# Patch attention tokens, text fusion, self-attention and routed expert feed-forward layers

A Trainium2 kernel in raw Bass, and a series of changes to it. Each change is traced through the code, then its result is given.

The kernel works through C = 4 pairs of images, and tensors such as `h` hold each image of a pair on one half of the 128 partitions. The PE, ScalarE and VectorE all walk `STRETCH`, whose entries (step, d, k) run for pair `at + d`, so that patch pooling of a later pair, self-attention of the current pair and the feed-forward of the previous pair interleave. GpSimd builds `sel`, the routed expert weights plus `wsI`, one group at a time from `route`. Eight PSUM banks are divided among the stages, with `bF` and `bG` serving the second layer norm, the setup product and the feed-forward. Semaphores, most of them counting upwards over the pairs, order the hand-overs between engines.

## The inputs

The reference program's inputs, by name, type and shape:

~~~text
x: float32 [8, 64, 64, 64]
txt: float32 [8, 128, 64]
L0_tok_Wq: float32 [64, 64]
L0_tok_bq: float32 [64]
L0_tok_Wk: float32 [64, 64]
L0_tok_bk: float32 [64]
L0_tok_Wv: float32 [64, 64]
L0_tok_bv: float32 [64]
L0_tok_Wo: float32 [64, 64]
L0_tok_bo: float32 [64]
L0_attn_Wq: float32 [64, 64]
L0_attn_bq: float32 [64]
L0_attn_Wk: float32 [64, 64]
L0_attn_bk: float32 [64]
L0_attn_Wv: float32 [64, 64]
L0_attn_bv: float32 [64]
L0_attn_beta: float32 [2]
L0_ffn_route_id: int32 [64]
L0_ffn_Wi: float32 [128, 64]
L0_ffn_bi: float32 [128]
L0_ffn_Wr: float32 [2, 16, 128, 128]
L0_ffn_br: float32 [2, 16, 128]
L0_ffn_Ws: float32 [2, 1, 128, 128]
L0_ffn_bs: float32 [2, 1, 128]
L0_ffn_Wo: float32 [64, 128]
L0_ffn_bo: float32 [64]
~~~

## The kernel

This version passes the check below.

~~~python
from contextlib import ExitStack
import concourse.bass as bass
from concourse import mybir
F32 = mybir.dt.float32
I32 = mybir.dt.int32
ALU = mybir.AluOpType
ACT = mybir.ActivationFunctionType
AX = mybir.AxisListType.X
P = 128
D = 64
NH, DH = 8, 8
B = 8
C = B // 2
G = 64
PIX = 64
QUART = 16
GP = 32
SLICE = 8
SLOT = 2 * NH
COLT = 32
TXT = 128
T = G + TXT
TT = T // 2
QT_N = T // D
HID = 128
NE = 16
NL = 2
RG = B * T // 64
GC = 2 * T // RG
LN_EPS = 1e-5
def _columns(parts):
    at, out = 0, {}
    for name, n in parts:
        out[name] = (at, n)
        at += n
    return out, at
EARLY, EARLY_N = _columns([("wqT", P), ("wk", P), ("bk", P), ("bq", 1), ("bv", 1), ("bo", 1), ("head", NH), ("mask", NH)])
MID, MID_N = _columns([
    ("ident", P), ("wv_head", NH * COLT), ("toT", P), ("center", P), ("mean", P), ("wqT", P), ("wkT", P), ("wvT", P), ("bq", 1),
    ("bk", 1), ("bv", 1), ("wiT", P), ("bi", 1), ("woT", D), ("bo", 1), ("brs", NL * HID), ("expert", 1),
    ("shared", 1), ("beta", 2), ("wsT", NL * HID)])
def early_fusion_kernel(nc: bass.Bass, x_ch, x_px, txt, early_d, mid_d, cos_d, wrT_d, route_d, out):
    with ExitStack() as ctx:
        def sb(name, shape, dt=F32):
            return ctx.enter_context(nc.sbuf_tensor(name, shape, dt))
        def sem(name):
            return ctx.enter_context(nc.semaphore(name))
        xch = sb("xch", [P, 3, G * PIX])
        xpx = sb("xpx", [P, 2, G // 2, P])
        early = sb("early", [P, EARLY_N])
        mid = sb("mid", [P, MID_N])
        cos = sb("cos", [P, 2, QT_N, T])
        wrT = sb("wrT", [P, NE, NL, HID])
        sel = sb("sel", [P, 2, GC, NL, HID])
        wsI = sb("wsI", [P, NL, HID])
        route = sb("route", [P, 64], I32)
        onehot = sb("onehot", [P, 64])
        biasg = sb("biasg", [P, NL, 64])
        epsc = sb("epsc", [P, 1])
        cosb = sb("cosb", [P, QT_N, T])
        qsum = sb("qsum", [P, 2, G])
        qm = sb("qm", [P, 2, G])
        qp = sb("qp", [P, G])
        qph = sb("qph", [P, G, NH])
        R = sb("R", [P, 2, G, COLT])
        ck = sb("ck", [P, G])
        cc = sb("cc", [P, 2, 8])
        mx = sb("mx", [P, 8])
        sh = sb("sh", [P, 8])
        nsh = sb("nsh", [P, 8])
        bqs = sb("bqs", [P, 1])
        E = sb("E", [P, 8, PIX])
        den = sb("den", [P, 8])
        rden = sb("rden", [P, 8])
        AT = sb("AT", [P, G // 2, COLT])
        zc = sb("zc", [P, 8, P])
        Z = sb("Z", [P, G, NH])
        ctxv = sb("ctxv", [P, G])
        h = sb("h", [P, C, T])
        h2 = sb("h2", [P, 2, T])
        sq = sb("sq", [P, 2, T])
        lv = sb("lv", [P, 2, T])
        rstd = sb("rstd", [P, 2, T])
        xn = sb("xn", [P, 2, T])
        QT = sb("QT", [P, T])
        KT = sb("KT", [P, T])
        V = sb("V", [TT, 2, P])
        Pr = sb("Pr", [P, QT_N, T])
        nmx = sb("nmx", [P, QT_N])
        pden = sb("pden", [P, QT_N])
        prden = sb("prden", [P, QT_N])
        PT = sb("PT", [TT, QT_N, 2, P])
        hid = sb("hid", [P, NL + 1, 2, T + COLT - RG])
        yt = sb("yt", [P, 2, 2, HID])
        hpre = sb("hpre", [P, 2, GC // 2, RG])
        outT = sb("outT", [P, C, T])
        bank = [ctx.enter_context(nc.psum_tensor(f"bank{i}", [P, 512], F32)) for i in range(8)]
        bS, bR = bank[0], bank[1]
        bZ = [bank[2], bank[3]]
        bA, bB = bank[4], bank[5]
        bF, bG = bank[6], bank[7]
        x_ch_in = [[sem(f"x_ch_in{c}_{k}") for k in range(4)] for c in range(C)]
        x_px_in = [[sem(f"x_px_in{c}_{k}") for k in range(2)] for c in range(C)]
        txt_in = [sem(f"txt_in{c}") for c in range(C)]
        early_in, mid_in, cos_in, wr_in, route_in = (sem(n) for n in ("early_in", "mid_in", "cos_in", "wr_in", "route_in"))
        out_stored = [sem(f"out_stored{c}") for c in range(C)]
        dve_zeroed, pool_zeroed, onehot_ready, bias_part, cosb_ready, biasg_made, biasg_ready = (
            sem(n) for n in ("dve_zeroed", "pool_zeroed", "onehot_ready", "bias_part", "cosb_ready", "biasg_made", "biasg_ready"))
        wsi_ready, group_selected = (sem(n) for n in ("wsi_ready", "group_selected"))
        qsum_ready, q_ready, qp_made, qp_ready, qph_ready, c_made, r_ready, r_lo_copied, r_hi_copied, ck_masked, cc_ready = (
            sem(n) for n in ("qsum_ready", "q_ready", "qp_made", "qp_ready", "qph_ready", "c_made", "r_ready",
                             "r_lo_copied", "r_hi_copied", "ck_masked", "cc_ready"))
        scores_ready, mx_ready, sh_ready, nsh_ready, exp_ready, bqs_ready = (
            sem(n) for n in ("scores_ready", "mx_ready", "sh_ready", "nsh_ready", "exp_ready", "bqs_ready"))
        rden_ready, attn_ready, attnT_ready, at_lo_copied, at_hi_copied = (
            sem(n) for n in ("rden_ready", "attn_ready", "attnT_ready", "at_lo_copied", "at_hi_copied"))
        z_ready, zc_ready, zt_ready, z_lo_copied, z_hi_copied, ctx_ready, ctxv_ready, tok_ready, h_ready = (
            sem(n) for n in ("z_ready", "zc_ready", "zt_ready", "z_lo_copied", "z_hi_copied", "ctx_ready",
                             "ctxv_ready", "tok_ready", "h_ready"))
        xc_ready, sq_ready, var_ready, lv_ready, rstd_ready, xn_ready = (
            [sem(f"{n}{stage}") for stage in range(2)]
            for n in ("xc_ready", "sq_ready", "var_ready", "lv_ready", "rstd_ready", "xn_ready"))
        qk_ready, v_ready, qk_copied, v_copied, s_ready, biased, pexp_ready = (
            sem(n) for n in ("qk_ready", "v_ready", "qk_copied", "v_copied", "s_ready", "biased", "pexp_ready"))
        prden_ready, p_ready, pt_ready, pt0_copied, pt1_copied, pv_ready, h2_ready = (
            sem(n) for n in ("prden_ready", "p_ready", "pt_ready", "pt0_copied", "pt1_copied", "pv_ready", "h2_ready"))
        expand_ready, y_ready, yt_ready, ytt_ready, hpre_ready, hid_relued, wo_ready, out_ready = (
            sem(n) for n in ("expand_ready", "y_ready", "yt_ready", "ytt_ready", "hpre_ready", "hid_relued", "wo_ready", "out_ready"))
        def e(name, rows=slice(0, P)):
            at, n = EARLY[name]
            return early[rows, at:at + n]
        def m(name, rows=slice(0, P)):
            at, n = MID[name]
            return mid[rows, at:at + n]
        HALF = [slice(0, D), slice(D, P)]
        RELUS = 2 + 2 * NL
        INV = float(DH) ** -0.5
        brs = m("brs").rearrange("p (l n) -> p l n", l=NL)
        wsT = m("wsT").rearrange("p (l n) -> p l n", l=NL)
        wv_head = m("wv_head").rearrange("p (h n) -> p h n", h=NH)
        def att_scores(t):
            return [bB[:, 0:T], bB[:, T:2 * T], bA[:, 0:T]][t]
        def att_turned(t):
            return [bB[0:TT, 0:2 * P], bB[0:TT, 2 * P:], bA[0:TT, 0:2 * P]][t]
        def r_src(f, slot):
            return bR[:, 0:GP * NH].rearrange("p (m k s h) -> p m k s h", k=2, s=2, h=NH)[HALF[f], :, slot]
        def r_dst(c, k, f, slot):
            at = SLOT * slot + NH * f
            return R[:, c % 2, GP * k:GP * (k + 1)].rearrange("p (m k s) n -> p m k s n", k=2, s=2)[HALF[f], :, slot, :, at:at + NH]
        def at_src(sp):
            return bS[:].rearrange("p (g f h) -> p g f h", f=2, h=NH)[HALF[sp]]
        def at_dst(sp):
            return AT[:].rearrange("p g (f s h) -> p g f s h", f=2, s=2)[HALF[sp], :, :, sp]
        def zt_src(n, f):
            return bZ[n][:].rearrange("p (q k j f e) -> p q k j f e", q=2, k=2, j=4, f=2)[HALF[f], :, :, :, f]
        def zt_dst(n, f):
            return Z[:].rearrange("p (n q j k s) h -> p n q k j (s h)", n=2, q=2, j=4, k=2)[HALF[f], n]
        STRETCH = [
            ("scores", 1, 0), ("ln_center", 0, 0), ("ln_center", -1, 1), ("ln_square", 0, 0), ("ln_square", -1, 1),
            ("pool", 2, 0), ("scores", 1, 1), ("scores", 1, 2), ("ln_var", 0, 0), ("ln_var", -1, 1),
            ("ln_log", 0, 0), ("ln_rstd", 0, 0), ("ln_scale", 0, 0), ("ln_log", -1, 1), ("ln_rstd", -1, 1), ("ln_scale", -1, 1),
            ("scores", 1, 3), ("scores", 1, 4), ("scores", 1, 5), ("qk", 0, 0), ("v", 0, 0),
            ("qk_copy", 0, 0), ("v_copy", 0, 0), ("expand", -1, 0), ("expand", -1, 1), ("expand_relu", -1, 0), ("expand_relu", -1, 1), ("scores", 1, 6), ("scores", 1, 7),
            ("shift", 1, 0), ("exp", 1, 0), ("exp", 1, 1), ("attn_scores", 0, 0), ("attn_scores", 0, 1), ("attn_bias", 0, 0), ("attn_exp", 0, 0),
            ("attn_bias", 0, 1), ("attn_bias", 0, 2), ("attn_exp", 0, 1), ("attn_exp", 0, 2), ("setup", 1, 0), ("experts", -1, 0), ("experts", -1, 1), ("y_copy", -1, 0), ("y_copy", -1, 1),
            ("normalise", 1, 0), ("normalise", 1, 1), ("attn_norm", 0, 0), ("attn_norm", 0, 1), ("attn_norm", 0, 2), ("yturn", -1, 0), ("yturn", -1, 1), ("y_bias", -1, 0), ("y_bias", -1, 1), ("y_relu", -1, 0), ("y_relu", -1, 1),
            ("turn", 1, 0), ("turn", 1, 1),
            ("turn_copy", 1, 0), ("experts", -1, 2), ("experts", -1, 3), ("y_copy", -1, 2), ("y_copy", -1, 3), ("pool", 2, 1), ("pool", 2, 2), ("pool", 2, 3), ("mean", 2, 0), ("mean", 2, 1),
            ("attn_turn", 0, 0), ("attn_turn", 0, 1), ("attn_turn", 0, 2), ("attn_turn_copy", 0, 0), ("attn_turn_copy", 0, 1), ("z", 1, 0), ("z", 1, 1), ("z_copy", 1, 0),
            ("yturn", -1, 2), ("yturn", -1, 3), ("y_bias", -1, 2), ("y_bias", -1, 3), ("y_relu", -1, 2), ("y_relu", -1, 3), ("z", 1, 2), ("z", 1, 3), ("z_copy", 1, 1),
            ("attn_apply", 0, 0), ("attn_add", 0, 0), ("qp", 2, 0), ("qp_copy", 2, 0), ("qp_spread", 2, 0), ("r", 2, 0), ("r_copy", 2, 0), ("zturn", 1, 0), ("zturn_copy", 1, 0),
            ("project", -1, 0), ("project", -1, 1), ("output", -1, 0), ("output", -1, 1), ("zturn", 1, 1), ("zturn_copy", 1, 1), ("qp", 2, 1), ("qp_copy", 2, 1), ("qp_spread", 2, 1), ("r", 2, 1), ("r_copy", 2, 1),
            ("context", 1, 0), ("context_add", 1, 0), ("c", 2, 0), ("c_mask", 2, 0), ("c_pick", 2, 0), ("tokens", 1, 0), ("tokens_add", 1, 0)]
        ORDER = {"PE": STRETCH, "ACT": STRETCH, "DVE": STRETCH}
        SCHEDULE = {engine: [(step, at + d, k) for at in range(-2, C + 1) for step, d, k in order
                             if 0 <= at + d < C and (step != "setup" or at + d == 0)]
                    for engine, order in ORDER.items()}
        block = ctx.enter_context(nc.Block())
        @block.sync
        def _(sp):
            def load_ch(c):
                if c >= 3:
                    sp.wait_ge(scores_ready, c - 2)
                for k in range(4):
                    cols = slice(k * QUART * PIX, (k + 1) * QUART * PIX)
                    sp.dma_start(xch[:, c % 3, cols], x_ch[c, :, cols]).then_inc(x_ch_in[c][k], 16)
            def load_px(c):
                if c >= 2:
                    sp.wait_ge(z_ready, 2 * (c - 1))
                for k in range(2):
                    gp = slice(k * G // 4, (k + 1) * G // 4)
                    sp.dma_start(xpx[:, c % 2, gp, :], x_px[c, :, gp, :]).then_inc(x_px_in[c][k], 16)
            load_ch(0)
            sp.dma_start(route[:], route_d).then_inc(route_in, 16)
            sp.dma_start(mid[:], mid_d).then_inc(mid_in, 16)
            load_ch(1)
            load_px(0)
            sp.dma_start(cos[:], cos_d).then_inc(cos_in, 16)
            load_ch(2)
            load_px(1)
            for c in range(C):
                sp.dma_start(h[:, c, G:T], txt[c]).then_inc(txt_in[c], 16)
            sp.dma_start(wrT[:], wrT_d).then_inc(wr_in, 16)
            load_ch(3)
            load_px(2)
            load_px(3)
            for c in range(C):
                sp.wait_ge(out_ready, 2 * (c + 1))
                sp.dma_start(out[c], outT[:, c, :]).then_inc(out_stored[c], 16)
            for c in range(C):
                sp.wait_ge(out_stored[c], 16)
        @block.gpsimd
        def _(pool):
            pool.memset(R[:, 1], 0.0).then_inc(pool_zeroed, 1)
            pool.memset(AT[:], 0.0).then_inc(pool_zeroed, 1)
            pool.wait_ge(mid_in, 16)
            for l in range(NL):
                pool.tensor_tensor(wsI[:, l, :], wsT[:, l, :], m("ident"), ALU.add).then_inc(wsi_ready, 1)
            pool.wait_ge(wsi_ready, NL)
            pool.wait_ge(wr_in, 16)
            pool.wait_ge(route_in, 16)
            for c in range(C):
                if c >= 2:
                    pool.wait_ge(y_ready, 2 * NL * (c - 1))
                with pool.Fori(0, GC // 4) as b:
                    experts = [pool.value_load(route[0:1].rearrange("p (b i) -> p b i", i=4)[:, bass.ds(b + GC // 4 * c, 1), i],
                                               min_val=0, max_val=NE - 1) for i in range(4)]
                    for i, ex in enumerate(experts):
                        pool.tensor_tensor(sel[:, c % 2].rearrange("p (b i) l n -> p b i l n", i=4)[:, bass.ds(b, 1), i],
                                           wrT[:, bass.ds(ex, 1)], wsI[:].rearrange("p (o l) n -> p o l n", o=1),
                                           ALU.add).then_inc(group_selected, 1)
        @block.scalar
        def _(act):
            act.dma_start(early[:], early_d).then_inc(early_in, 16)
            act.preload_act_table_set("natural_log_exp_and_others")
            for step, c, k in SCHEDULE["ACT"]:
                if step == "r_copy":
                    act.wait_ge(r_ready, 2 * c + k + 1)
                    if c == 0:
                        act.wait_ge(dve_zeroed, 2)
                    if c == 1:
                        act.wait_ge(pool_zeroed, 1)
                    for slot in range(2):
                        act.activation(r_dst(c, k, 0, slot), r_src(0, slot), ACT.Copy).then_inc(r_lo_copied, 1)
                elif step == "exp":
                    act.wait_ge(nsh_ready, c + 1)
                    if c > 0:
                        act.wait_ge(attnT_ready, 2 * c)
                    for s in range(4 * k, 4 * k + 4):
                        act.activation(E[:, s, :], bS[:, PIX * s:PIX * (s + 1)], ACT.Exp, bias=nsh[:, s:s + 1],
                                       accum_out=den[:, s:s + 1]).then_inc(exp_ready, 1)
                elif step == "turn_copy":
                    act.wait_ge(attnT_ready, 2 * (c + 1))
                    if c == 0:
                        act.wait_ge(pool_zeroed, 2)
                    if c > 0:
                        act.wait_ge(z_ready, 2 * c)
                    act.activation(at_dst(0), at_src(0), ACT.Copy).then_inc(at_lo_copied, 1)
                elif step == "z_copy":
                    act.wait_ge(z_ready, 2 * c + k + 1)
                    if c > 0:
                        act.wait_ge(zt_ready, 2 * c)
                    act.activation(zc[:, 4 * k:4 * k + 4, :], bZ[k][:].rearrange("p (q n) -> p q n", q=4),
                                   ACT.Copy).then_inc(zc_ready, 1)
                elif step == "zturn_copy":
                    act.wait_ge(zt_ready, 2 * c + k + 1)
                    if c > 0:
                        act.wait_ge(ctx_ready, c)
                    for q in range(2):
                        act.activation(zt_dst(k, 0)[:, q], zt_src(k, 0)[:, q], ACT.Copy).then_inc(z_lo_copied, 1)
                elif step == "ln_square":
                    act.wait_ge(xc_ready[k], c + 1)
                    act.activation(sq[:, k], [bA, bF][k][:, 0:T], ACT.Square).then_inc(sq_ready[k], 1)
                elif step == "ln_log":
                    act.wait_ge(var_ready[k], c + 1)
                    if c == 0:
                        act.wait_ge(dve_zeroed, 1)
                    act.activation(lv[:, k], [bB, bG][k][:, 0:T], ACT.Ln, bias=epsc[:, 0:1]).then_inc(lv_ready[k], 1)
                elif step == "ln_rstd":
                    act.wait_ge(lv_ready[k], c + 1)
                    if c > 0:
                        act.wait_ge(xn_ready[k], c)
                    act.activation(rstd[:, k], lv[:, k], ACT.Exp, scale=-0.5).then_inc(rstd_ready[k], 1)
                elif step == "qk_copy":
                    act.wait_ge(qk_ready, c + 1)
                    if c == 0:
                        act.wait_ge(bqs_ready, 1)
                    act.activation(QT[:], bB[:, 0:T], ACT.Identity, bias=bqs[:, 0:1], scale=float(D) ** -0.5).then_inc(qk_copied, 1)
                    act.activation(KT[:], bB[:, T:2 * T], ACT.Identity, bias=m("bk")).then_inc(qk_copied, 1)
                elif step == "v_copy":
                    act.wait_ge(v_ready, c + 1)
                    act.activation(V[:], bA[0:TT, 0:2 * P].rearrange("p (a n) -> p a n", a=2),
                                   ACT.Copy).then_inc(v_copied, 1)
                elif step == "attn_exp":
                    act.wait_ge(biased, QT_N * c + k + 1)
                    act.activation(Pr[:, k, :], Pr[:, k, :], ACT.Exp, bias=nmx[:, k:k + 1], scale=-1.0,
                                   accum_out=pden[:, k:k + 1]).then_inc(pexp_ready, 1)
                elif step == "attn_turn_copy" and k == 0:
                    act.wait_ge(pt_ready, QT_N * c + 2)
                    act.activation(PT[:, 0:2], bB[0:TT].rearrange("p (a t q) -> p a t q", a=2, t=2),
                                   ACT.Copy).then_inc(pt0_copied, 1)
                elif step == "expand_relu":
                    act.wait_ge(expand_ready, 2 * c + k + 1)
                    act.activation(hid[:, 0, k, 0:T], [bF, bG][k][:, 0:T], ACT.Relu, bias=m("bi")).then_inc(hid_relued, 1)
                elif step == "y_copy":
                    l, f = k // 2, k % 2
                    act.wait_ge(y_ready, 2 * NL * c + k + 1)
                    if c + l > 0:
                        act.wait_ge(ytt_ready, 2 * NL * c + k - 1)
                    act.activation(yt[:, f], [bF, bG][f][:, 0:2 * P].rearrange("p (b n) -> p b n", b=2),
                                   ACT.Copy).then_inc(yt_ready, 1)
                elif step == "y_relu":
                    act.wait_ge(hpre_ready, 2 * NL * c + k + 1)
                    act.activation(hid[:, k // 2 + 1, k % 2, 0:T], hpre[:, k % 2].rearrange("p g n -> p (g n)"),
                                   ACT.Relu).then_inc(hid_relued, 1)
        @block.vector
        def _(dve):
            dve.memset(epsc[:], LN_EPS).then_inc(dve_zeroed, 1)
            dve.memset(R[:, 0], 0.0).then_inc(dve_zeroed, 1)
            dve.memset(hid[:, :, :, T:], 0.0).then_inc(dve_zeroed, 1)
            dve.wait_ge(early_in, 16)
            for step, c, k in SCHEDULE["DVE"]:
                if step == "pool":
                    dve.wait_ge(x_ch_in[c][k], 16)
                    dve.tensor_reduce(qsum[:, c % 2, QUART * k:QUART * (k + 1)],
                                      xch[:, c % 3, QUART * PIX * k:QUART * PIX * (k + 1)]
                                      .rearrange("p (g n) -> p g n", n=PIX), AX, ALU.add).then_inc(qsum_ready, 1)
                elif step == "mean":
                    dve.wait_ge(qsum_ready, 4 * c + 2 * (k + 1))
                    GS = slice(GP * k, GP * (k + 1))
                    dve.tensor_scalar(qm[:, c % 2, GS], qsum[:, c % 2, GS], 1.0 / PIX, None, ALU.mult).then_inc(q_ready, 1)
                elif step == "qp_copy":
                    dve.wait_ge(qp_made, 2 * c + k + 1)
                    if c > 0:
                        dve.wait_ge(c_made, c)
                    dve.tensor_scalar(qp[:, GP * k:GP * (k + 1)], bR[:, 0:GP], e("bq"), INV, ALU.add, ALU.mult).then_inc(qp_ready, 1)
                elif step == "qp_spread":
                    dve.wait_ge(qp_ready, 2 * c + k + 1)
                    if c > 0:
                        dve.wait_ge(r_ready, 2 * c)
                    dve.tensor_tensor(qph[:, GP * k:GP * (k + 1)],
                                      qp[:, GP * k:GP * (k + 1)].rearrange("p (g o) -> p g o", o=1).to_broadcast([P, GP, NH]),
                                      e("head").rearrange("p (o h) -> p o h", o=1).to_broadcast([P, GP, NH]),
                                      ALU.mult).then_inc(qph_ready, 1)
                elif step == "r_copy":
                    dve.wait_ge(r_ready, 2 * c + k + 1)
                    if c == 1:
                        dve.wait_ge(pool_zeroed, 1)
                    for slot in range(2):
                        dve.tensor_copy(r_dst(c, k, 1, slot), r_src(1, slot)).then_inc(r_hi_copied, 1)
                elif step == "c_mask":
                    dve.wait_ge(c_made, c + 1)
                    dve.tensor_tensor(ck[:].rearrange("p (q n s) -> p q n s", q=4, s=2),
                                      bR[:, 0:G].rearrange("p (q n s) -> p q n s", q=4, s=2),
                                      e("mask").rearrange("p (o n q) -> p o n q", o=1, q=1).to_broadcast([P, 4, NH, 2]),
                                      ALU.mult).then_inc(ck_masked, 1)
                elif step == "c_pick":
                    dve.wait_ge(ck_masked, c + 1)
                    dve.tensor_reduce(cc[:, c % 2].rearrange("p (q s) -> p q s", s=2),
                                      ck[:].rearrange("p (q n s) -> p q s n", q=4, s=2), AX, ALU.add).then_inc(cc_ready, 1)
                elif step == "setup":
                    dve.wait_ge(mid_in, 16)
                    dve.wait_ge(route_in, 16)
                    dve.tensor_scalar(onehot[:], route[:], m("expert"), m("shared"), ALU.is_equal,
                                      ALU.add).then_inc(onehot_ready, 1)
                    dve.wait_ge(cos_in, 16)
                    dve.tensor_scalar(cosb[:], cos[:, 0], m("beta")[:, 0:1], None, ALU.mult).then_inc(bias_part, 1)
                    dve.wait_ge(bias_part, 1)
                    dve.scalar_tensor_tensor(out=cosb[:], in0=cos[:, 1], scalar=m("beta")[:, 1:2], in1=cosb[:],
                                             op0=ALU.mult, op1=ALU.add).then_inc(cosb_ready, 1)
                    dve.tensor_scalar(bqs[:], m("bq"), float(D) ** -0.5, None, ALU.mult).then_inc(bqs_ready, 1)
                    dve.wait_ge(biasg_made, 1)
                    dve.tensor_copy(biasg[:], bF[:, 0:NL * 64].rearrange("p (l g) -> p l g", l=NL)).then_inc(biasg_ready, 1)
                elif step == "shift":
                    S = bS[:].rearrange("p (s n) -> p s n", n=PIX)
                    dve.wait_ge(scores_ready, c + 1)
                    dve.tensor_reduce(mx[:], S, AX, ALU.max).then_inc(mx_ready, 1)
                    dve.wait_ge(mx_ready, c + 1)
                    dve.wait_ge(cc_ready, c + 1)
                    dve.tensor_tensor(sh[:], mx[:], cc[:, c % 2], ALU.add).then_inc(sh_ready, 1)
                    dve.wait_ge(sh_ready, c + 1)
                    if c > 0:
                        dve.wait_ge(exp_ready, 8 * c)
                    dve.tensor_tensor(nsh[:], cc[:, c % 2], sh[:], ALU.subtract).then_inc(nsh_ready, 1)
                elif step == "normalise":
                    SS = slice(4 * k, 4 * k + 4)
                    dve.wait_ge(exp_ready, 8 * c + 4 * (k + 1))
                    dve.reciprocal(rden[:, SS], den[:, SS]).then_inc(rden_ready, 1)
                    dve.wait_ge(rden_ready, 2 * c + k + 1)
                    dve.tensor_tensor(E[:, SS], E[:, SS], rden[:, SS].rearrange("p (s o) -> p s o", o=1)
                                      .to_broadcast([P, 4, PIX]), ALU.mult).then_inc(attn_ready, 1)
                elif step == "turn_copy":
                    dve.wait_ge(attnT_ready, 2 * (c + 1))
                    if c == 0:
                        dve.wait_ge(pool_zeroed, 2)
                    if c > 0:
                        dve.wait_ge(z_ready, 2 * c)
                    dve.tensor_copy(at_dst(1), at_src(1)).then_inc(at_hi_copied, 1)
                elif step == "zturn_copy":
                    dve.wait_ge(zt_ready, 2 * c + k + 1)
                    if c > 0:
                        dve.wait_ge(ctx_ready, c)
                    for q in range(2):
                        dve.tensor_copy(zt_dst(k, 1)[:, q], zt_src(k, 1)[:, q]).then_inc(z_hi_copied, 1)
                elif step == "context_add":
                    dve.wait_ge(ctx_ready, c + 1)
                    dve.tensor_scalar(ctxv[:], bZ[0][:, 0:G], e("bv"), None, ALU.add).then_inc(ctxv_ready, 1)
                elif step == "tokens_add":
                    dve.wait_ge(tok_ready, c + 1)
                    dve.scalar_tensor_tensor(out=h[:, c, 0:G], in0=bZ[1][:, 0:G], scalar=e("bo"), in1=qm[:, c % 2, :],
                                             op0=ALU.add, op1=ALU.add).then_inc(h_ready, 1)
                elif step == "ln_scale":
                    dve.wait_ge(rstd_ready[k], c + 1)
                    dve.tensor_tensor(xn[:, k], [bA, bF][k][:, 0:T], rstd[:, k], ALU.mult).then_inc(xn_ready[k], 1)
                elif step == "attn_bias":
                    dve.wait_ge(s_ready, 2 * c + k // 2 + 1)
                    if k == 0 and c == 0:
                        dve.wait_ge(cosb_ready, 1)
                    dve.tensor_tensor_reduce(Pr[:, k, :], att_scores(k), cosb[:, k, :],
                                             -1.0, 3.0e38, ALU.add, ALU.min, nmx[:, k:k + 1]).then_inc(biased, 1)
                elif step == "attn_norm":
                    dve.wait_ge(pexp_ready, QT_N * c + k + 1)
                    dve.reciprocal(prden[:, k:k + 1], pden[:, k:k + 1]).then_inc(prden_ready, 1)
                    dve.wait_ge(prden_ready, QT_N * c + k + 1)
                    dve.tensor_scalar(Pr[:, k, :], Pr[:, k, :], prden[:, k:k + 1], None, ALU.mult).then_inc(p_ready, 1)
                elif step == "attn_turn_copy" and k == 1:
                    dve.wait_ge(pt_ready, QT_N * (c + 1))
                    dve.tensor_copy(PT[:, 2], att_turned(2).rearrange("p (t q) -> p t q", t=2)).then_inc(pt1_copied, 1)
                elif step == "attn_add":
                    dve.wait_ge(pv_ready, c + 1)
                    dve.scalar_tensor_tensor(out=h2[:, c % 2, :], in0=bB[:, 0:T], scalar=m("bv"), in1=h[:, c, :],
                                             op0=ALU.add, op1=ALU.add).then_inc(h2_ready, 1)
                elif step == "y_bias":
                    l, f = k // 2, k % 2
                    dve.wait_ge(ytt_ready, 2 * NL * c + k + 1)
                    if c + l > 0:
                        dve.wait_ge(hid_relued, RELUS * c + k + 1 if l else RELUS * c - 1 + f)
                    if c + k == 0:
                        dve.wait_ge(biasg_ready, 1)
                    at = GC * c + GC // 2 * f
                    dve.tensor_tensor(hpre[:, f], [bF, bG][f][:, 2 * P:].rearrange("p (g n) -> p g n", n=COLT)[:, :, 0:RG],
                                      biasg[:, l, at:at + GC // 2].rearrange("p (g o) -> p g o", o=1)
                                      .to_broadcast([P, GC // 2, RG]), ALU.add).then_inc(hpre_ready, 1)
                elif step == "output":
                    dve.wait_ge(wo_ready, 2 * c + k + 1)
                    dve.scalar_tensor_tensor(out=outT[HALF[k], c, :], in0=[bF, bG][k][HALF[k], 0:T], scalar=m("bo", HALF[k]),
                                             in1=h2[HALF[k], c % 2, :], op0=ALU.add, op1=ALU.add).then_inc(out_ready, 1)
        @block.tensor
        def _(pe):
            for step, c, k in SCHEDULE["PE"]:
                if step == "qp":
                    pe.wait_ge(q_ready, 2 * c + k + 1)
                    if c + k == 0:
                        pe.wait_ge(early_in, 16)
                    if k == 0 and c > 0:
                        pe.wait_ge(ck_masked, c)
                    if k == 1:
                        pe.wait_ge(r_lo_copied, 4 * c + 2)
                        pe.wait_ge(r_hi_copied, 4 * c + 2)
                    pe.matmul(bR[:, 0:GP], e("wqT"), qm[:, c % 2, GP * k:GP * (k + 1)], start=True, stop=True).then_inc(qp_made, 1)
                elif step == "r":
                    pe.wait_ge(qph_ready, 2 * c + k + 1)
                    pe.matmul(bR[:, 0:GP * NH], e("wk"), qph[:, GP * k:GP * (k + 1)].rearrange("p g h -> p (g h)"),
                              start=True, stop=True).then_inc(r_ready, 1)
                elif step == "c":
                    pe.wait_ge(r_lo_copied, 4 * (c + 1))
                    pe.wait_ge(r_hi_copied, 4 * (c + 1))
                    pe.matmul(bR[:, 0:G], e("bk"), qp[:], start=True, stop=True).then_inc(c_made, 1)
                elif step == "scores":
                    if k % 4 == 0:
                        pe.wait_ge(r_lo_copied, 4 * c + 2 * (k // 4 + 1))
                        pe.wait_ge(r_hi_copied, 4 * c + 2 * (k // 4 + 1))
                    if k == 0:
                        if c > 0:
                            pe.wait_ge(at_lo_copied, c)
                            pe.wait_ge(at_hi_copied, c)
                    q, s = k // 2, k % 2
                    if s == 0:
                        pe.wait_ge(x_ch_in[c][q], 16)
                    for slot in range(2):
                        for j in range(4):
                            g = 16 * q + 4 * j + 2 * slot + s
                            mm = pe.matmul(bS[COLT * j:COLT * (j + 1), PIX * k:PIX * (k + 1)],
                                           R[:, c % 2, g, :], xch[:, c % 3, PIX * g:PIX * (g + 1)],
                                           start=(k == 0 and slot == 0), stop=(slot == 1),
                                           skip_group_check=True, tile_position=(0, COLT * j))
                    if k == 7:
                        mm.then_inc(scores_ready, 1)
                elif step == "turn":
                    pe.wait_ge(attn_ready, 2 * c + k + 1)
                    if k == 0:
                        pe.wait_ge(exp_ready, 8 * (c + 1))
                        if c == 0:
                            pe.wait_ge(mid_in, 16)
                    for q in (2 * k, 2 * k + 1):
                        mm = pe.transpose(bS[:, P * q:P * (q + 1)],
                                          E[:, 2 * q:2 * q + 2, :].rearrange("p s n -> p (s n)"), m("ident"))
                    mm.then_inc(attnT_ready, 1)
                elif step == "z":
                    if k == 0:
                        pe.wait_ge(at_lo_copied, c + 1)
                        pe.wait_ge(at_hi_copied, c + 1)
                        if c > 0:
                            pe.wait_ge(ctxv_ready, c)
                    if k == 2 and c > 0:
                        pe.wait_ge(h_ready, c)
                    if k % 2 == 0:
                        pe.wait_ge(x_px_in[c][k // 2], 16)
                    for slot in range(2):
                        for j in range(4):
                            gp = 8 * k + 2 * j + slot
                            at = P * (2 * (k % 2) + slot)
                            mm = pe.matmul(bZ[k // 2][COLT * j:COLT * (j + 1), at:at + P], AT[:, gp, :],
                                           xpx[:, c % 2, gp, :], start=True, stop=True, tile_position=(0, COLT * j))
                    if k % 2:
                        mm.then_inc(z_ready, 1)
                elif step == "zturn":
                    pe.wait_ge(zc_ready, 2 * c + k + 1)
                    for q in range(4):
                        mm = pe.transpose(bZ[k][:, P * q:P * (q + 1)], zc[:, 4 * k + q, :], m("ident"))
                    mm.then_inc(zt_ready, 1)
                elif step == "context":
                    pe.wait_ge(z_lo_copied, 4 * (c + 1))
                    pe.wait_ge(z_hi_copied, 4 * (c + 1))
                    for i in range(4):
                        for f in range(2):
                            for t in range(2):
                                hd = 4 * t + i
                                mm = pe.matmul(bZ[0][D * f + COLT * t:D * f + COLT * (t + 1), 0:G],
                                               wv_head[HALF[f], hd, :], Z[HALF[f], :, hd], start=(i == 0), stop=(i == 3),
                                               skip_group_check=True, tile_position=(D * f, D * f + COLT * t))
                    mm.then_inc(ctx_ready, 1)
                elif step == "tokens":
                    pe.wait_ge(ctxv_ready, c + 1)
                    pe.matmul(bZ[1][:, 0:G], m("toT"), ctxv[:], start=True, stop=True).then_inc(tok_ready, 1)
                elif step == "setup":
                    pe.wait_ge(onehot_ready, 1)
                    for l in range(NL):
                        mm = pe.matmul(bF[:, 64 * l:64 * (l + 1)], brs[:, l, :], onehot[:], start=True, stop=True)
                    mm.then_inc(biasg_made, 1)
                elif step == "ln_center":
                    if k == 0:
                        pe.wait_ge(h_ready, c + 1)
                        pe.wait_ge(txt_in[c], 16)
                        if c > 0:
                            pe.wait_ge(pt1_copied, c)
                        pe.matmul(bA[:, 0:T], m("center"), h[:, c, :], start=True, stop=True).then_inc(xc_ready[0], 1)
                    else:
                        pe.wait_ge(h2_ready, c + 1)
                        if c > 0:
                            pe.wait_ge(out_ready, 2 * c)
                        else:
                            pe.wait_ge(biasg_ready, 1)
                        pe.matmul(bF[:, 0:T], m("center"), h2[:, c % 2, :], start=True, stop=True).then_inc(xc_ready[1], 1)
                elif step == "ln_var":
                    pe.wait_ge(sq_ready[k], c + 1)
                    if k == 0 and c > 0:
                        pe.wait_ge(h2_ready, c)
                    pe.matmul([bB, bG][k][:, 0:T], m("mean"), sq[:, k], start=True, stop=True).then_inc(var_ready[k], 1)
                elif step == "qk":
                    pe.wait_ge(xn_ready[0], c + 1)
                    pe.matmul(bB[:, 0:T], m("wqT"), xn[:, 0], start=True, stop=True)
                    pe.matmul(bB[:, T:2 * T], m("wkT"), xn[:, 0], start=True, stop=True).then_inc(qk_ready, 1)
                elif step == "v":
                    pe.wait_ge(xn_ready[0], c + 1)
                    for a in range(2):
                        mm = pe.matmul(bA[0:TT, P * a:P * (a + 1)], xn[:, 0, TT * a:TT * (a + 1)], m("wvT"),
                                       start=True, stop=True)
                    mm.then_inc(v_ready, 1)
                elif step == "attn_scores":
                    pe.wait_ge(qk_copied, 2 * (c + 1))
                    if k == 1:
                        pe.wait_ge(v_copied, c + 1)
                    for t in ([0, 1], [2])[k]:
                        for f in range(2):
                            mm = pe.matmul(att_scores(t)[HALF[f]], QT[HALF[f], D * t:D * (t + 1)], KT[HALF[f], :],
                                           start=True, stop=True, tile_position=(D * f, D * f))
                    mm.then_inc(s_ready, 1)
                elif step == "attn_turn":
                    pe.wait_ge(p_ready, QT_N * c + k + 1)
                    if k == 0:
                        pe.wait_ge(biased, QT_N * c + 2)
                    for t in range(2):
                        mm = pe.transpose(att_turned(k)[:, P * t:P * (t + 1)], Pr[:, k, TT * t:TT * (t + 1)], m("ident"))
                    mm.then_inc(pt_ready, 1)
                elif step == "attn_apply":
                    pe.wait_ge(pt0_copied, c + 1)
                    pe.wait_ge(pt1_copied, c + 1)
                    for t in range(2):
                        for f in range(2):
                            mm = pe.matmul(bB[HALF[f], 0:T], V[:, t, D * f:D * (f + 1)], PT[:, :, t, D * f:D * (f + 1)],
                                           start=(t == 0), stop=(t == 1))
                    mm.then_inc(pv_ready, 1)
                elif step == "expand":
                    pe.wait_ge(xn_ready[1], c + 1)
                    pe.matmul([bF, bG][k][:, 0:T], m("wiT", HALF[k]), xn[HALF[k], 1, :], start=True, stop=True).then_inc(expand_ready, 1)
                elif step == "experts":
                    l, f = k // 2, k % 2
                    pe.wait_ge(hid_relued, RELUS * c + k + 1)
                    if l == 0:
                        pe.wait_ge(group_selected, GC * c + GC // 2 * (f + 1))
                    if c + k == 0:
                        pe.wait_ge(dve_zeroed, 3)
                    for b in range(2):
                        for j in range(4):
                            g = 4 * b + j
                            mm = pe.matmul([bF, bG][f][COLT * j:COLT * (j + 1), P * b:P * (b + 1)],
                                           hid[:, l, f, RG * g:RG * g + COLT], sel[:, c % 2, GC // 2 * f + g, l, :],
                                           start=True, stop=True, tile_position=(0, COLT * j))
                    mm.then_inc(y_ready, 1)
                elif step == "yturn":
                    pe.wait_ge(yt_ready, 2 * NL * c + k + 1)
                    for b in range(2):
                        mm = pe.transpose([bF, bG][k % 2][:, P * (2 + b):P * (3 + b)], yt[:, k % 2, b, :], m("ident"))
                    mm.then_inc(ytt_ready, 1)
                elif step == "project":
                    pe.wait_ge(hid_relued, RELUS * c + 4 + k + 1)
                    pe.matmul([bF, bG][k][HALF[k], 0:T], m("woT"), hid[:, NL, k, 0:T], start=True, stop=True).then_inc(wo_ready, 1)
def kernel(**inputs):
    import numpy as np
    import concourse.bacc as bacc
    from concourse.bass_utils import run_bass_kernel_spmd
    a = {k: np.asarray(v) for k, v in inputs.items()}
    f32 = np.float32
    x = a["x"].reshape(C, 2, D, 8, 8, 8, 8)
    x = x.transpose(0, 1, 2, 3, 5, 4, 6).reshape(C, P, G, PIX)
    x_ch = np.ascontiguousarray(x.reshape(C, P, G * PIX))
    x_px = np.ascontiguousarray(
        x.reshape(C, P, G // 2, 2, PIX).transpose(0, 3, 4, 2, 1).reshape(C, P, G // 2, P))
    txt = np.ascontiguousarray(a["txt"].reshape(C, 2, TXT, D).transpose(0, 1, 3, 2).reshape(C, P, TXT))
    def twice(v):
        return np.concatenate([v, v], axis=0)
    def put(dst, at, v):
        dst[:v.shape[0], at[0]:at[0] + v.shape[1]] = v
    def diag2(v):
        out = np.zeros((P, P), f32)
        out[:D, :D] = v
        out[D:, D:] = v
        return out
    early = np.zeros((P, EARLY_N), f32)
    put(early, EARLY["wqT"], diag2(a["L0_tok_Wq"].T))
    put(early, EARLY["wk"], diag2(a["L0_tok_Wk"]))
    bk = np.zeros((2, NH, DH, NH, 2, NH), f32)
    for f in range(2):
        for hd in range(NH):
            bk[f, hd, :, :, f, hd] = a["L0_tok_bk"].reshape(NH, DH)[hd][:, None]
    put(early, EARLY["bk"], bk.reshape(P, P))
    put(early, EARLY["bq"], twice(a["L0_tok_bq"])[:, None])
    put(early, EARLY["bv"], twice(a["L0_tok_bv"])[:, None])
    put(early, EARLY["bo"], twice(a["L0_tok_bo"])[:, None])
    put(early, EARLY["head"], twice(np.repeat(np.eye(NH, dtype=f32), DH, axis=0)))
    put(early, EARLY["mask"], np.repeat(np.eye(NH, dtype=f32), SLOT, axis=0))
    mid = np.zeros((P, MID_N), f32)
    put(mid, MID["ident"], np.eye(P, dtype=f32))
    wv = np.zeros((D, NH, COLT // DH, DH), f32)
    for hd in range(NH):
        wv[:, hd, hd % (COLT // DH)] = a["L0_tok_Wv"].T[:, DH * hd:DH * (hd + 1)]
    put(mid, MID["wv_head"], twice(wv.reshape(D, NH * COLT)))
    put(mid, MID["toT"], diag2(a["L0_tok_Wo"].T))
    put(mid, MID["center"], diag2(np.eye(D, dtype=f32) - f32(1.0 / D)))
    put(mid, MID["mean"], diag2(np.full((D, D), 1.0 / D, f32)))
    put(mid, MID["wqT"], diag2(a["L0_attn_Wq"].T))
    put(mid, MID["wkT"], diag2(a["L0_attn_Wk"].T))
    put(mid, MID["wvT"], diag2(a["L0_attn_Wv"].T))
    put(mid, MID["bq"], twice(a["L0_attn_bq"])[:, None])
    put(mid, MID["bk"], twice(a["L0_attn_bk"])[:, None])
    put(mid, MID["bv"], twice(a["L0_attn_bv"])[:, None])
    put(mid, MID["wiT"], twice(a["L0_ffn_Wi"].T))
    put(mid, MID["bi"], a["L0_ffn_bi"][:, None])
    put(mid, MID["woT"], a["L0_ffn_Wo"].T)
    put(mid, MID["bo"], twice(a["L0_ffn_bo"])[:, None])
    br = np.zeros((P, NL, HID), f32)
    br[:NE] = a["L0_ffn_br"].transpose(1, 0, 2)
    br[NE] = a["L0_ffn_bs"][:, 0]
    put(mid, MID["brs"], br.reshape(P, NL * HID))
    rows = np.arange(P)
    put(mid, MID["expert"], np.where(rows < NE, rows, -1).astype(f32)[:, None])
    put(mid, MID["shared"], (rows == NE).astype(f32)[:, None])
    put(mid, MID["beta"], np.broadcast_to(a["L0_attn_beta"], (P, 2)))
    idx = np.arange(T, dtype=f32)
    dist = np.abs(idx[:, None] - idx[None, :])
    cosines = [np.cos(f32(2.0 * np.pi) * dist / f32(t)).astype(f32) for t in (24.0, 720.0)]
    cosines = np.stack(cosines).reshape(2, QT_N, D, T).transpose(2, 0, 1, 3)
    put(mid, MID["wsT"], a["L0_ffn_Ws"][:, 0].transpose(2, 0, 1).reshape(P, NL * HID))
    arrays = {
        "x_ch": x_ch, "x_px": x_px, "txt_ch": txt, "early_in_dram": early, "mid_in_dram": mid,
        "cos_in_dram": twice(cosines),
        "wrT_in": np.ascontiguousarray(a["L0_ffn_Wr"].transpose(3, 1, 0, 2)),
        "route_ids": np.ascontiguousarray(np.broadcast_to(a["L0_ffn_route_id"], (P, 64))),
    }
    nc = bacc.Bacc("TRN2", target_bir_lowering=False, num_devices=1)
    args = [nc.dram_tensor(n, v.shape, mybir.dt.from_np(v.dtype), kind="ExternalInput").ap() for n, v in arrays.items()]
    args.append(nc.dram_tensor("out_dram", (C, P, T), F32, kind="ExternalOutput").ap())
    early_fusion_kernel(nc, *args)
    r = run_bass_kernel_spmd(nc, [arrays], core_ids=[0])
    got = r.results[0]["out_dram"].reshape(C, 2, D, T).transpose(0, 1, 3, 2)
    return np.ascontiguousarray(got.reshape(B, T, D))
~~~

## The check

Each version is built for the chip and then run in the instruction-level simulator with its race detector on. The run must end, and the outputs must be finite and agree with the reference within bounds. A version can fail by a data race (a PSUM bank conflict among them), a semaphore race, a deadlock, NaN or inf, wrong values, a read of memory that it has not written, or a refusal by the build. The simulator fills memory that was never written with NaN and refuses most reads of bytes that still belong to an earlier tile.

## Change 1, to the kernel above

~~~diff
--- before.py
+++ after.py
@@ -300,8 +300,10 @@
                     act.activation(PT[:, 0:2], bB[0:TT].rearrange("p (a t q) -> p a t q", a=2, t=2),
                                    ACT.Copy).then_inc(pt0_copied, 1)
                 elif step == "expand_relu":
-                    act.wait_ge(expand_ready, 2 * c + k + 1)
-                    act.activation(hid[:, 0, k, 0:T], [bF, bG][k][:, 0:T], ACT.Relu, bias=m("bi")).then_inc(hid_relued, 1)
+                    act.wait_ge(expand_ready, c + 1)
+                    for f in range(2):
+                        act.activation(hid[:, 0, f, 0:T], [bF, bG][f][:, 0:T], ACT.Relu,
+                                       bias=m("bi")).then_inc(hid_relued, 1)
                 elif step == "y_copy":
                     l, f = k // 2, k % 2
                     act.wait_ge(y_ready, 2 * NL * c + k + 1)
~~~

The change makes each `expand_relu` step wait for `expand_ready` at `c + 1` and apply the Relu to both `bF` and `bG`, leaving `STRETCH` and the `expand` step as they were. Two things are to be checked: whether `expand_ready` at `c + 1` implies that both banks hold their `expand` output, and whether `hid_relued` rises by `RELUS` per `c`, as its waiters count.

`STRETCH` keeps `("expand", -1, 0)` and `("expand", -1, 1)`. The first writes `bF` and the second `bG`, and each matmul adds one to `expand_ready`. For c = 0 the first `expand_relu` waits for 1, which the `bF` matmul alone supplies on completing. Its loop then reads `bF` and, at f = 1, `bG`. The one semaphore wait in the step of the `bG` matmul is `pe.wait_ge(xn_ready[1], c + 1)`, so it can be writing all 128 partitions of `bG` while ScalarE reads them. The Trainium skill, in "PSUM — Partial Sum Buffer", counts a TensorE write and a ScalarE read of one bank and quadrant at once as a collision that corrupts the read.

Each of the two `expand_relu` steps now adds 2 to `hid_relued`, and the four `y_relu` steps add 4: 8 per `c`, against `RELUS` = 6. So `experts` at k = 2, c = 0 finds its count of 3 before `y_relu` has written `hid[:, 1, 0]`. That second fault stands later in `STRETCH`; the unordered read of `bG` comes first.

Verdict: it fails with a data race.

Result: the version failed with a data race.

~~~text
PsumBankConflict: PSUM bank conflict (core 0): Activation READ(bank7) and the earlier PE WRITE(bank7) both use PSUM bank 7, partitions 0-31, and nothing orders them: the earlier instruction is PE instruction #347 and engine Activation is only synchronized with PE instructions through #346. Two engines may not access one 2048-byte PSUM bank within the same 32-partition quadrant at the same time, reads included and whether or not their bytes overlap (here partitions 0-127 on PE and 0-127 on Activation): the bank is one single-ported RAM per partition and the hardware does not arbitrate. On trn2 the NEFF runs to completion and NRT reports TRAINIUM_NC_ERROR_TYPE_PSUM_COLLISION (NRT_EXEC_COMPLETED_WITH_ERR, code 1004), a colliding read can return corrupted data and a colliding Activation or DVE write is mostly dropped; measured for every pairing of a PE write, an Activation read or write and a DVE read or write in one block, clean across quadrants and across banks. Order the two with a semaphore wait, or put them on different banks. (neuron-cc's scheduler fences such pairs, in a pass concourse does not run; Tile serializes the accesses to each PSUM bank.)
[cut]
~~~

## Change 2, to the kernel above

~~~diff
--- before.py
+++ after.py
@@ -593,7 +593,9 @@
                     mm.then_inc(pv_ready, 1)
                 elif step == "expand":
                     pe.wait_ge(xn_ready[1], c + 1)
-                    pe.matmul([bF, bG][k][:, 0:T], m("wiT", HALF[k]), xn[HALF[k], 1, :], start=True, stop=True).then_inc(expand_ready, 1)
+                    for f in range(2):
+                        mm = pe.matmul([bF, bG][f][:, 0:T], m("wiT", HALF[f]), xn[HALF[f], 1, :], start=True, stop=True)
+                    mm.then_inc(expand_ready, 1)
                 elif step == "experts":
                     l, f = k // 2, k % 2
                     pe.wait_ge(hid_relued, RELUS * c + k + 1)
~~~

The change makes each `expand` step write both `bF` and `bG` and increment `expand_ready` after the second matmul, leaving `STRETCH` and `expand_relu` as they were. Two things are to be checked: whether `expand_ready` rises by the two per `c` that `expand_relu` counts on, and whether every `expand` write of `bF` is ordered against the `expand_relu` read of `bF`.

Two `expand` entries per `c` remain in `STRETCH`, and each step ends in one `mm.then_inc(expand_ready, 1)`. The semaphore therefore rises by 2 per `c`, and the waits `2 * c + k + 1`, which are 1 and 2 for c = 0, are both reached.

The PE now issues four matmuls per `c`: `bF`, `bG` at k = 0, then `bF`, `bG` at k = 1, with increments on the second and the fourth. For c = 0 the `expand_relu` at k = 0 waits for 1, so it follows the first two only. The third matmul writes `bF[:, 0:T]` again on all 128 partitions, and the wait of its step, `xn_ready[1]` at 1, was already met at k = 0. ScalarE's read of `bF[:, 0:T]` and this third write are therefore ordered neither way. The repeated product has the same values, yet that does not protect the read: the Trainium skill's "PSUM — Partial Sum Buffer" describes a TensorE write meeting a ScalarE read in one bank and quadrant as a collision that returns wrong elements.

Verdict: it fails with a data race.

Result: the version failed with a data race.

~~~text
PsumBankConflict: PSUM bank conflict (core 0): Activation READ(bank6) and the earlier PE WRITE(bank6) both use PSUM bank 6, partitions 0-31, and nothing orders them: the earlier instruction is PE instruction #348 and engine Activation is only synchronized with PE instructions through #347. Two engines may not access one 2048-byte PSUM bank within the same 32-partition quadrant at the same time, reads included and whether or not their bytes overlap (here partitions 0-127 on PE and 0-127 on Activation): the bank is one single-ported RAM per partition and the hardware does not arbitrate. On trn2 the NEFF runs to completion and NRT reports TRAINIUM_NC_ERROR_TYPE_PSUM_COLLISION (NRT_EXEC_COMPLETED_WITH_ERR, code 1004), a colliding read can return corrupted data and a colliding Activation or DVE write is mostly dropped; measured for every pairing of a PE write, an Activation read or write and a DVE read or write in one block, clean across quadrants and across banks. Order the two with a semaphore wait, or put them on different banks. (neuron-cc's scheduler fences such pairs, in a pass concourse does not run; Tile serializes the accesses to each PSUM bank.)
[cut]
~~~

## Change 3, to the kernel above

~~~diff
--- before.py
+++ after.py
@@ -93,6 +93,7 @@
         hid = sb("hid", [P, NL + 1, 2, T + COLT - RG])
         yt = sb("yt", [P, 2, 2, HID])
         hpre = sb("hpre", [P, 2, GC // 2, RG])
+        dummy = sb("poolpad", [P, 32])
         outT = sb("outT", [P, C, T])
         bank = [ctx.enter_context(nc.psum_tensor(f"bank{i}", [P, 512], F32)) for i in range(8)]
         bS, bR = bank[0], bank[1]
@@ -160,7 +161,7 @@
             ("pool", 2, 0), ("scores", 1, 1), ("scores", 1, 2), ("ln_var", 0, 0), ("ln_var", -1, 1),
             ("ln_log", 0, 0), ("ln_rstd", 0, 0), ("ln_scale", 0, 0), ("ln_log", -1, 1), ("ln_rstd", -1, 1), ("ln_scale", -1, 1),
             ("scores", 1, 3), ("scores", 1, 4), ("scores", 1, 5), ("qk", 0, 0), ("v", 0, 0),
-            ("qk_copy", 0, 0), ("v_copy", 0, 0), ("expand", -1, 0), ("expand", -1, 1), ("expand_relu", -1, 0), ("expand_relu", -1, 1), ("scores", 1, 6), ("scores", 1, 7),
+            ("qk_copy", 0, 0), ("v_copy", 0, 0), ("expand", -1, 0), ("expand_relu", -1, 0), ("scores", 1, 6), ("scores", 1, 7),
             ("shift", 1, 0), ("exp", 1, 0), ("exp", 1, 1), ("attn_scores", 0, 0), ("attn_scores", 0, 1), ("attn_bias", 0, 0), ("attn_exp", 0, 0),
             ("attn_bias", 0, 1), ("attn_bias", 0, 2), ("attn_exp", 0, 1), ("attn_exp", 0, 2), ("setup", 1, 0), ("experts", -1, 0), ("experts", -1, 1), ("y_copy", -1, 0), ("y_copy", -1, 1),
             ("normalise", 1, 0), ("normalise", 1, 1), ("attn_norm", 0, 0), ("attn_norm", 0, 1), ("attn_norm", 0, 2), ("yturn", -1, 0), ("yturn", -1, 1), ("y_bias", -1, 0), ("y_bias", -1, 1), ("y_relu", -1, 0), ("y_relu", -1, 1),
@@ -300,8 +301,10 @@
                     act.activation(PT[:, 0:2], bB[0:TT].rearrange("p (a t q) -> p a t q", a=2, t=2),
                                    ACT.Copy).then_inc(pt0_copied, 1)
                 elif step == "expand_relu":
-                    act.wait_ge(expand_ready, 2 * c + k + 1)
-                    act.activation(hid[:, 0, k, 0:T], [bF, bG][k][:, 0:T], ACT.Relu, bias=m("bi")).then_inc(hid_relued, 1)
+                    act.wait_ge(expand_ready, c + 1)
+                    for f in range(2):
+                        act.activation(hid[:, 0, f, 0:T], [bF, bG][f][:, 0:T], ACT.Relu,
+                                       bias=m("bi")).then_inc(hid_relued, 1)
                 elif step == "y_copy":
                     l, f = k // 2, k % 2
                     act.wait_ge(y_ready, 2 * NL * c + k + 1)
@@ -593,7 +596,9 @@
                     mm.then_inc(pv_ready, 1)
                 elif step == "expand":
                     pe.wait_ge(xn_ready[1], c + 1)
-                    pe.matmul([bF, bG][k][:, 0:T], m("wiT", HALF[k]), xn[HALF[k], 1, :], start=True, stop=True).then_inc(expand_ready, 1)
+                    for f in range(2):
+                        mm = pe.matmul([bF, bG][f][:, 0:T], m("wiT", HALF[f]), xn[HALF[f], 1, :], start=True, stop=True)
+                    mm.then_inc(expand_ready, 1)
                 elif step == "experts":
                     l, f = k // 2, k % 2
                     pe.wait_ge(hid_relued, RELUS * c + k + 1)
~~~

The change merges the two `expand` and two `expand_relu` entries per `c` into one each, every step looping over both halves, and allocates an SBUF tensor `dummy` that no instruction uses. Two things are to be checked: whether the one `expand_ready` increment per `c` covers the matmuls into both `bF` and `bG`, and whether `hid_relued` still reaches each count that `experts`, `y_bias` and `project` await.

The one `expand` step per `c` issues the matmul into `bF`, then the one into `bG`, and `mm` names the second when `mm.then_inc(expand_ready, 1)` is attached. The Trainium skill, in "TensorE: Matmul & The Clock Gate", states that matmuls complete in program order, so the increment implies that both banks are written. The counts 1 to 4 meet the waits `c + 1` for c = 0 to 3. Both writes also follow the layer norm's reads of these banks, through the chain `lv_ready[1]`, `rstd_ready[1]`, `xn_ready[1]`.

`expand_relu` adds 2 to `hid_relued`, f = 0 first, and four `y_relu` steps add 4, which makes `RELUS` = 6. Within a `c`, counts 1 and 2 stand for `hid[:, 0, 0]` and `hid[:, 0, 1]`, 3 and 4 for layer 1, 5 and 6 for layer 2. `experts` waits for 1 to 4 and reads those four tiles. `project` waits for 5 and 6. `y_bias` waits for 3 and 4, or for the previous pair's 5 and 6, each given by the `y_relu` that last read its half of `hpre`. `dummy` is named by no instruction; it takes 128 bytes of each partition, and with it the `sb` tensors sum to 212156 bytes per partition, under the roughly 208 KiB that can be used.

Verdict: it passes the check.

Result: the version passed the check.

## Change 4, on top of change 3

This one passes the check and is taken as given; later changes start from it.

~~~diff
--- before.py
+++ after.py
@@ -93,7 +93,6 @@
         hid = sb("hid", [P, NL + 1, 2, T + COLT - RG])
         yt = sb("yt", [P, 2, 2, HID])
         hpre = sb("hpre", [P, 2, GC // 2, RG])
-        dummy = sb("poolpad", [P, 32])
         outT = sb("outT", [P, C, T])
         bank = [ctx.enter_context(nc.psum_tensor(f"bank{i}", [P, 512], F32)) for i in range(8)]
         bS, bR = bank[0], bank[1]
~~~

## Change 5, on top of change 4

~~~diff
--- before.py
+++ after.py
@@ -595,9 +595,7 @@
                     mm.then_inc(pv_ready, 1)
                 elif step == "expand":
                     pe.wait_ge(xn_ready[1], c + 1)
-                    for f in range(2):
-                        mm = pe.matmul([bF, bG][f][:, 0:T], m("wiT", HALF[f]), xn[HALF[f], 1, :], start=True, stop=True)
-                    mm.then_inc(expand_ready, 1)
+                    pe.matmul([bF, bG][k][:, 0:T], m("wiT", HALF[k]), xn[HALF[k], 1, :], start=True, stop=True).then_inc(expand_ready, 1)
                 elif step == "experts":
                     l, f = k // 2, k % 2
                     pe.wait_ge(hid_relued, RELUS * c + k + 1)
~~~

The change makes the `expand` step issue one matmul, into the bank and from the half of `xn` that `k` selects, while `STRETCH` and the looping `expand_relu` stay as they are. Two things are to be checked: whether `expand_ready` reaches `c + 1` for each `expand_relu`, and whether both `bF` and `bG` hold the `wiT` product when `expand_relu` reads them.

`STRETCH` holds one `("expand", -1, 0)` and one `("expand_relu", -1, 0)`, so `expand` runs once per `c`, always with k = 0. Its single matmul adds one to `expand_ready`, which reads 1, 2, 3, 4 after c = 0 to 3. Each `expand_relu` waits for `c + 1`, and that count is reached.

With k = 0, `[bF, bG][k]` is `bF` and `HALF[k]` is rows 0 to 63, so `bF` receives its product. The last write of `bG[:, 0:T]` ahead of `expand_relu` is the `ln_var` matmul at k = 1, the variance. ScalarE already waited on `var_ready[1]` for that write in `ln_log`, so the read at f = 1 is ordered and finite, but it stores the Relu of variance plus `bi` in `hid[:, 0, 1, 0:T]`.

Rows 64 to 127 of `xn[:, 1]` never enter the feed-forward. The wrong tile passes through `experts` at k = 1 and 3 and `project` at k = 1 into `outT[HALF[k], c, :]`, the second image of every pair. Images 1, 3, 5 and 7 get a feed-forward term computed from variances in place of their normalised tokens.

Verdict: it gives wrong values.

Result: the version gave wrong values.

~~~text
output 0 (8, 192, 64): relative error 6.904e-02 (under 2e-2 is asked for); farthest at (3, 104, 42): 0.1253858208656311 for 0.24324287474155426
~~~
